# A change to a kernel

A Trainium2 kernel in Tile for eight cores. Each change is traced through the code before it is run; then its result is given, and at the end why.

## The inputs

From the reference program:

~~~python
kernel_name = 'mk_xattn_ffn_d2_seqx_r4_faa24a'
~~~

The reference program's inputs, by name, type and shape, before any split over the cores:

~~~text
x: bfloat16 [4, 512, 512]
ctx_512: bfloat16 [4, 512, 128]
L0_xattn_W_k: bfloat16 [128, 128]
L0_xattn_b_k: bfloat16 [128]
L0_xattn_ln_gamma: bfloat16 [512]
L0_xattn_ln_beta: bfloat16 [512]
L0_ffn_router_w: bfloat16 [16, 512]
L0_ffn_e_bias: bfloat16 [16]
L0_ffn_gate_up_proj: bfloat16 [16, 384, 512]
L0_ffn_down_proj: bfloat16 [16, 512, 192]
L0_ffn_shared_gate_w: bfloat16 [192, 512]
L0_ffn_shared_up_w: bfloat16 [192, 512]
L0_ffn_shared_down_w: bfloat16 [512, 192]
L1_xattn_Wq: bfloat16 [512, 512]
L1_xattn_Wkv_expand: bfloat16 [1024, 128]
L1_xattn_Wout: bfloat16 [512, 512]
L1_ffn_W1: bfloat16 [2048, 512]
L1_ffn_W2: bfloat16 [512, 2048]
~~~

## The kernel

This version passes the check below.

~~~python
import concourse.bass as bass
from concourse import mybir
F32 = mybir.dt.float32
BF = mybir.dt.bfloat16
I16 = mybir.dt.int16
ALU = mybir.AluOpType
ACTF = mybir.ActivationFunctionType
AX = mybir.AxisListType
ENG = mybir.EngineType
P = 128
NG = 8
ON_ACT = set()
NS = 4
F, L = 1, 0
ORDER = """
kv pr hF hF kv hL pr hF hL hL hF nb hL pr pr pr hF pr hL pr pr hF sdm rt g1 pr g0 pr d1 pr hF g2 hF d0 F8 F8
hF F8 F8 hF hL F0 F0 F0 g3 F1 F1 F1 F2 F0 d3 F2 F1 d2 F2 F0 d4 g4 g5 F1 F2 F3 F3 d5 F3 hL hL F2 hL L8 F3 hL mk
L8 L8 g6 F3 L0 L0 L0 L0 L1 L1 L1 L8 L1 F4 F4 F4 F5 F5 L0 F5 d7 F6 L2 L2 F6 F6 F4 F5 g7 L1 F4 L2 F5 F7 F7 F6 d6
L2 F7 F6 L3 L3 F7 L3 F7 L4 L4 L3 L2 L4 L5 eF L5 L5 aF L4 aF L3 L6 L6 L5 L6 L7 L6 L4 L7 L7 aF aF L5 L7 aF aF w2
L6 aF L7 eL pr aF aF aF w2 w2 aF aF aF aF aF aF aF aF aF aF aF aL pr aF aF aF aF aF aF pr aL aF aF aF aF aF aF
aF aL vF aF aF aF aL vF aF aF aF aF aF aL aL aF aF vF vF aF vF aF aL aL aL aL aL aL aL aL vF aL aL aL aL aL aL
aL aL vF aL aL aL vF aL aL aL aL vF vF aL aL aL aL aL aF aL aL aL aL aL aL aF vL fF aL vL fF aL vL vL fF fF vL
vL fF aL fF fF aL fF fF fL fL w2 nF fF fF nF fL fL nF fF nF fF sF fL fL fL fL fL fL fL fL nL nL nL nL fL nL nL
nL nL fL sL
"""
def input_shard_spec():
    return {
        "x": (("core_a", "core_b"), None, None),
        "ctx_512": (("core_a", "core_b"), None, None),
    }
def kernel(tc, ins, outs):
    nc = tc.nc
    out = outs[0][:, :, :]
    x_d = ins["x"][:, :, :]
    ctx_d = ins["ctx_512"][:, :, :]
    pid = nc.partition_id()
    par = pid % 2
    from contextlib import ExitStack
    with ExitStack() as st:
        W = st.enter_context(tc.sbuf_pool(name="w", bufs=1))
        WB = st.enter_context(tc.sbuf_pool(name="wb", bufs=1))
        S = st.enter_context(tc.sbuf_pool(name="s", bufs=2))
        R3 = st.enter_context(tc.sbuf_pool(name="r3", bufs=3))
        PS = st.enter_context(tc.psum_pool(name="ps", bufs=5))
        PA = st.enter_context(tc.psum_pool(name="pa", bufs=3))
        st.enter_context(tc.manual_schedule())
        def mm_ps(shape, dt=F32):
            return PS.tile(shape, dt, name="mm", tag="mm")
        def dmaT(dst, src):
            return nc.sync.dma_start_transpose(out=dst, in_=src)
        nat2 = WB.tile([P, 3072], BF, name="nat2", tag="guT", bufs=NG)
        ctxn = nat2[:, 0:512].rearrange("p (t k) -> p t k", k=P)
        Wkn = nat2[:, 512:640]
        sdn = nat2[:, 640:1408].rearrange("p (t k) -> p t k", k=192)
        rn = nat2[0:16, 1408:1920]
        g_row = nat2[:, 1920:2432]
        b_row = nat2[:, 2432:2944]
        nc.sync.dma_start(out=ctxn, in_=ctx_d[0].rearrange("(t p) k -> p t k", p=P))
        nc.sync.dma_start(out=Wkn, in_=ins["L0_xattn_W_k"][:, :])
        nat = WB.tile([P, 3, 1024], BF, name="nat", tag="guT", bufs=NG)
        sgn = nat[0:96, 1, :].rearrange("p (t k) -> p t k", k=512)
        nc.sync.dma_start(out=sgn, in_=ins["L0_ffn_shared_gate_w"][:, :].rearrange("(t p) k -> p t k", p=96))
        sun = nat[0:96, 2, :].rearrange("p (t k) -> p t k", k=512)
        nc.sync.dma_start(out=sun, in_=ins["L0_ffn_shared_up_w"][:, :].rearrange("(t p) k -> p t k", p=96))
        nc.sync.dma_start(out=sdn, in_=ins["L0_ffn_shared_down_w"][:, :].rearrange("(p t) k -> p t k", p=P))
        nc.sync.dma_start(out=rn, in_=ins["L0_ffn_router_w"][:, :])
        x_bf = W.tile([P, 2, 512], BF, name="x_bf")
        xv = x_d.rearrange("b (s i h) d -> i (b h) s d", s=2, h=2)
        for s in (F, L):
            nc.scalar.dma_start(out=x_bf[:, s, :], in_=xv[:, bass.ds(par, 1), s, :].rearrange("i o d -> i (o d)"))
        Wkvn = nat[:, 0, :].rearrange("p (t k) -> p t k", k=P)
        nc.scalar.dma_start(out=Wkvn, in_=ins["L1_xattn_Wkv_expand"][:, :].rearrange("(p t) k -> p t k", p=P))
        warm = W.tile([P, 1], F32, name="warm")
        nc.vector.memset(warm[:], 0.0)
        warm2 = W.tile([P, 1], F32, name="warm2")
        nc.scalar.activation(out=warm2[:], in_=warm[:], func=ACTF.Exp)
        ident = W.tile([P, P], BF, name="ident")
        nc.gpsimd.memset(ident[:], 1.0)
        nc.gpsimd.affine_select(out=ident[:], in_=ident[:], compare_op=ALU.is_equal, fill=0.0, base=0,
                                pattern=[[-1, P]], channel_multiplier=1)
        nc.gpsimd.dma_start(out=g_row, in_=ins["L0_xattn_ln_gamma"][:].unsqueeze(0).to_broadcast([P, 512]))
        nc.gpsimd.dma_start(out=b_row, in_=ins["L0_xattn_ln_beta"][:].unsqueeze(0).to_broadcast([P, 512]))
        eb_bf = W.tile([P, 16], BF, name="eb_bf")
        nc.gpsimd.dma_start(out=eb_bf[:], in_=ins["L0_ffn_e_bias"][:].unsqueeze(0).to_broadcast([P, 16]))
        gu_d = ins["L0_ffn_gate_up_proj"][:, :, :]
        dn_d = ins["L0_ffn_down_proj"][:, :, :].rearrange("e h i -> (e h) i")
        guT, dT, dR = [], [], []
        for p in range(8):
            g = WB.tile([P, 4, 768], BF, name="guT", tag="guT", bufs=NG)
            dmaT(g[:], gu_d[2 * p : 2 * p + 2].rearrange("e r k -> (e r) k"))
            guT.append(g)
            if p % 2 == 0:
                rows = dn_d[1024 * p : 1024 * p + 2048]
                dd = WB.tile([P, 2, 2048], BF, name="dT", tag="dT", bufs=4)
                dmaT(dd[:, 0:1, :], rows[:, 0:128])
                dmaT(dd[:, 1:2, :], rows[:, 64:192])
                for k in range(2):
                    dT.append(dd[:, 0, 1024 * k : 1024 * k + 1024])
                    dR.append(dd[:, 1, 1024 * k : 1024 * k + 1024])
        WqT = W.tile([P, 4, 512], BF, name="WqT")
        dmaT(WqT[:], ins["L1_xattn_Wq"][:, :])
        WoT = W.tile([P, 4, 512], BF, name="WoT")
        dmaT(WoT[:], ins["L1_xattn_Wout"][:, :])
        W1T = W.tile([P, 4, 2048], BF, name="W1T")
        for k in range(4):
            dmaT(W1T[:, :, 512 * k : 512 * k + 512], ins["L1_ffn_W1"][512 * k : 512 * k + 512, :])
        W2P = []
        def load_w2(k):
            t = WB.tile([P, 6, 512], BF, name="W2p", tag="guT", bufs=NG)
            dmaT(t[:, 0:4, :], ins["L1_ffn_W2"][:, 512 * k : 512 * k + 512])
            W2P.append(t)
        mhalf = W.tile([P, 1], F32, name="mhalf")
        nc.gpsimd.memset(mhalf[:], -0.5)
        one = W.tile([P, 1], BF, name="one")
        nc.gpsimd.memset(one[:], 1.0)
        wm = W.tile([P, 260], F32, name="wm")
        nc.gpsimd.memset(wm[:], 0.0)
        nc.gpsimd.affine_select(out=wm[:], in_=wm[:], compare_op=ALU.is_ge, fill=1e30, base=1,
                                pattern=[[-1, 260]], channel_multiplier=2)
        mask = W.tile([P, 512], F32, name="mask")
        nc.gpsimd.memset(mask[:, 0:256], 0.0)
        V = W.tile([P, 4, 16, 33], BF, name="V")
        nc.vector.memset(V[:], 1.0)
        def rpow(dst, src):
            nc.gpsimd.tensor_tensor(out=dst, in0=src, in1=mhalf[:], op=ALU.pow)
        def ln_stats(src, nm, mul):
            bs = S.tile([P, 6], F32, name="bs", tag=nm + "bs")
            nc.vector.bn_stats(out=bs[:], in_=src)
            mv = S.tile([P, 2], F32, name="mv", tag=nm + "mv")
            nc.vector.bn_aggr(out=mv[:], in_=bs[:])
            ve = S.tile([P, 1], F32, name="ve", tag=nm + "ve")
            c = 1.0 / (mul * mul)
            nc.vector.tensor_scalar(out=ve[:], in0=mv[:, 1:2], scalar1=c, scalar2=1e-5 * c, op0=ALU.mult, op1=ALU.add)
            rs = S.tile([P, 1], F32, name="rs", tag=nm + "rs")
            rpow(rs[:], ve[:])
            return mv, rs
        def norm(dst, src, mv, rs, nm):
            if nm in ON_ACT:
                nb = S.tile([P, 1], F32, name="nb")
                nc.vector.scalar_tensor_tensor(out=nb[:], in0=mv[:, 0:1], scalar=-1.0, in1=rs[:], op0=ALU.mult, op1=ALU.mult)
                nc.scalar.activation(out=dst, in_=src, func=ACTF.Identity, bias=nb[:], scale=rs[:])
            else:
                nc.vector.tensor_scalar(out=dst, in0=src, scalar1=mv[:, 0:1], scalar2=rs[:], op0=ALU.subtract, op1=ALU.mult)
        def ev(nm):
            return nc.scalar.copy if nm in ON_ACT else nc.vector.tensor_copy
        def transp_mm(src):
            tp = mm_ps([P, 4, P], BF)
            for c in range(4):
                nc.tensor.transpose(tp[:, c, :], src[:, c * P : (c + 1) * P], ident[:])
            return tp
        def transp_ev(tp, nm, eng):
            dst = S.tile([P, 4, P], BF, name="xT", tag="l2xT" if nm == "l2" else "xT")
            eng(out=dst[:], in_=tp[:])
            return dst
        def transp(src, nm, eng=None):
            tp = transp_mm(src)
            dst = S.tile([P, 4, P], BF, name="xT", tag="l2xT" if nm == "l2" else "xT")
            (eng or nc.vector.tensor_copy)(out=dst[:], in_=tp[:])
            return dst
        cwT = W.tile([P, 5, P], BF, name="cwT")
        ctxT = cwT[:, 0:4, :].rearrange("p t j -> p (t j)")
        WkT = cwT[:, 4, :]
        kvc = W.tile([P, 4, P], BF, name="kvc")
        kvcT = W.tile([P, 512], BF, name="kvcT")
        eb_row = W.tile([P, 16], F32, name="eb_row")
        rT = W.tile([P, 4, 16], BF, name="rT")
        def g_kv():
            tp = mm_ps([P, 5, P], BF)
            for t in range(4):
                nc.tensor.transpose(tp[:, t, :], ctxn[:, t, :], ident[:])
            nc.tensor.transpose(tp[:, 4, :], Wkn, ident[:])
            ms = mm_ps([P, 1])
            for t in range(4):
                nc.tensor.matmul(ms[:], lhsT=ctxn[:, t, :], rhs=one[:], start=(t == 0), stop=(t == 3))
            nc.vector.tensor_copy(out=cwT[:], in_=tp[:])
            mn = W.tile([P, 1], F32, name="mn")
            nc.vector.tensor_scalar(out=mn[:], in0=ms[:], scalar1=-1.0 / 512, scalar2=None, op0=ALU.mult)
            mhi = W.tile([P, 1], BF, name="mhi")
            nc.vector.tensor_copy(out=mhi[:], in_=mn[:])
            mlo = W.tile([P, 1], BF, name="mlo")
            nc.vector.tensor_tensor(out=mlo[:], in0=mn[:], in1=mhi[:], op=ALU.subtract)
            yield
            kvp = mm_ps([P, 4, P])
            for t in range(4):
                nc.tensor.matmul(kvp[:, t, :], lhsT=cwT[:, t, :], rhs=WkT, start=True, stop=False)
                nc.tensor.matmul(kvp[:, t, :], lhsT=mhi[:].to_broadcast([P, P]), rhs=WkT, start=False, stop=False)
                nc.tensor.matmul(kvp[:, t, :], lhsT=mlo[:].to_broadcast([P, P]), rhs=WkT, start=False, stop=True)
            nc.scalar.copy(out=kvc[:], in_=kvp[:])
            mk = mm_ps([P, 1])
            nc.tensor.matmul(mk[:], lhsT=WkT, rhs=mhi[:], start=True, stop=False)
            nc.tensor.matmul(mk[:], lhsT=WkT, rhs=mlo[:], start=False, stop=True)
            kvtp = mm_ps([P, 512])
            nc.tensor.matmul(kvtp[:], lhsT=WkT, rhs=ctxT, start=True, stop=True)
            mks = W.tile([P, 1], F32, name="mks")
            nc.vector.tensor_copy(out=mks[:], in_=mk[:])
            nc.vector.tensor_scalar(out=kvcT[:], in0=kvtp[:], scalar1=mks[:], scalar2=None, op0=ALU.add)
            yield
        x1, x2, x3, xT2, cwbs, acc = [None] * 2, [None] * 2, [None] * 2, [None] * 2, [None] * 2, [None] * 2
        def xt0(s):
            tp = mm_ps([P, 4, P], BF)
            for c in range(4):
                nc.tensor.transpose(tp[:, c, :], x_bf[:, s, c * P : (c + 1) * P], ident[:])
            t = S.tile([P, 4, P], BF, name="xT")
            nc.vector.tensor_copy(out=t[:], in_=tp[:])
            return t
        ve0 = [None, None]
        def x_var(s):
            bs = S.tile([P, 6], F32, name="bs0")
            nc.vector.bn_stats(out=bs[:], in_=x_bf[:, s, :])
            mv = S.tile([P, 2], F32, name="mv0")
            nc.vector.bn_aggr(out=mv[:], in_=bs[:])
            ve0[s] = S.tile([P, 1], F32, name="ve0")
            nc.vector.tensor_scalar(out=ve0[s][:], in0=mv[:, 1:2], scalar1=512e-6, scalar2=512e-11, op0=ALU.mult, op1=ALU.add)
        def g_head(s):
            xT = xt0(s)
            yield
            x_var(s)
            yield
            op_ = mm_ps([P, P])
            for c in range(4):
                nc.tensor.matmul(op_[:], lhsT=kvc[:, c, :], rhs=xT[:, c, :], start=(c == 0), stop=(c == 3))
            oT = S.tile([P, P], BF, name="oT")
            nc.vector.tensor_scalar(out=oT[:], in0=op_[:], scalar1=-1.0, scalar2=None, op0=ALU.mult)
            z = mm_ps([P, 512])
            nc.tensor.matmul(z[:], lhsT=oT[:], rhs=kvcT[:], start=True, stop=True)
            junk = S.tile([P, 512], BF, name="junk")
            ssq = S.tile([P, 1], F32, name="ssq")
            nc.scalar.activation(out=junk[:], in_=z[:], func=ACTF.Square, accum_out=ssq[:])
            yield
            ve2 = S.tile([P, 1], F32, name="ve2")
            nc.vector.scalar_tensor_tensor(out=ve2[:], in0=ssq[:], scalar=1.0 / 512, in1=ve0[s][:], op0=ALU.mult, op1=ALU.add)
            cf = S.tile([P, 1], F32, name="cf")
            rpow(cf[:], ve2[:])
            yield
            u = R3.tile([P, 512], F32, name="u", tag="sm", bufs=NS)
            nc.vector.scalar_tensor_tensor(out=u[:], in0=z[:], scalar=cf[:], in1=g_row, op0=ALU.mult, op1=ALU.mult)
            mx = S.tile([P, 1], F32, name="mx0")
            nc.vector.tensor_tensor_reduce(out=u[:], in0=u[:], in1=b_row, scale=1.0, scalar=3e38, op0=ALU.add, op1=ALU.min, accum_out=mx[:])
            es = S.tile([P, 1], F32, name="es0")
            nc.scalar.activation(out=u[:], in_=u[:], func=ACTF.Exp, bias=mx[:], scale=-1.0, accum_out=es[:])
            yield
            ri = S.tile([P, 1], F32, name="ri0")
            nc.vector.reciprocal(out=ri[:], in_=es[:])
            x1[s] = W.tile([P, 512], F32, name="xr", tag=f"xr{s}", bufs=2)
            nc.vector.scalar_tensor_tensor(out=x1[s][:], in0=u[:], scalar=ri[:], in1=x_bf[:, s, :], op0=ALU.mult, op1=ALU.add)
            mv, rs = ln_stats(x1[s][:], "l2", 1.0)
            yield
            xn = S.tile([P, 512], BF, name="xn")
            nc.vector.tensor_scalar(out=xn[:], in0=x1[s][:], scalar1=mv[:, 0:1], scalar2=rs[:], op0=ALU.subtract, op1=ALU.mult)
            xT2[s] = transp(xn[:], "l2", nc.vector.tensor_copy if s == F else nc.scalar.copy)
            yield
            xnf = R3.tile([P, 512], F32, name="xnf", tag="sm", bufs=NS)
            nc.vector.tensor_scalar(out=xnf[:], in0=x1[s][:], scalar1=mv[:, 0:1], scalar2=rs[:], op0=ALU.subtract, op1=ALU.mult)
            xlo = S.tile([P, 512], BF, name="xlo", tag="junk")
            nc.vector.tensor_tensor(out=xlo[:], in0=xnf[:], in1=xn[:], op=ALU.subtract)
            yield
            xloT = transp(xlo[:], "l2lo", nc.scalar.copy)
            lg = mm_ps([P, 16])
            for c in range(8):
                l = xT2[s] if c < 4 else xloT
                nc.tensor.matmul(lg[:], lhsT=l[:, c % 4, :], rhs=rT[:, c % 4, :], start=(c == 0), stop=(c == 7))
            en = S.tile([P, 16], F32, name="en")
            nc.scalar.activation(out=en[:], in_=lg[:], func=ACTF.Exp, scale=-1.0)
            yield
            nc.vector.tensor_scalar(out=en[:], in0=en[:], scalar1=1.0, scalar2=None, op0=ALU.add)
            sc = S.tile([P, 16], F32, name="sc")
            nc.vector.reciprocal(out=sc[:], in_=en[:])
            sel = S.tile([P, 16], F32, name="sel")
            nc.vector.tensor_tensor(out=sel[:], in0=sc[:], in1=eb_row, op=ALU.add)
            m8 = S.tile([P, 8], F32, name="m8")
            nc.vector.max(out=m8[:], in_=sel[:])
            nc.vector.tensor_copy(out=m8[:, 4:8], in_=m8[:, 0:4])
            sel2 = S.tile([P, 16], F32, name="sel2")
            nc.vector.match_replace(out=sel2[:], in_to_replace=m8[:], in_values=sel[:], imm_value=-3e38)
            msk = S.tile([P, 16], F32, name="msk")
            nc.vector.tensor_tensor(out=msk[:], in0=sel2[:], in1=sel[:], op=ALU.not_equal)
            ws = S.tile([P, 16], F32, name="ws")
            wsum = S.tile([P, 1], F32, name="wsum")
            nc.vector.tensor_tensor_reduce(out=ws[:], in0=msk[:], in1=sc[:], scale=1.0, scalar=1e-20, op0=ALU.mult, op1=ALU.add, accum_out=wsum[:])
            wr = S.tile([P, 1], F32, name="wr")
            nc.vector.reciprocal(out=wr[:], in_=wsum[:])
            cwb = S.tile([P, 16], BF, name="cwb")
            nc.vector.tensor_scalar(out=cwb[:], in0=ws[:], scalar1=wr[:], scalar2=0.5, op0=ALU.mult, op1=ALU.mult)
            cwbs[s] = cwb
            yield
        sgT = W.tile([P, 4, 192], BF, name="sgT")
        suT = W.tile([P, 4, 192], BF, name="suT")
        sd0 = W.tile([P, 512], BF, name="sd0")
        sd1 = W.tile([P, 512], BF, name="sd1")
        KT = W.tile([P, 4, 512], BF, name="KT")
        WkvT = W.tile([P, 1024], BF, name="WkvT")
        def g_prep():
            for src, dst in ((sgn, sgT), (sun, suT)):
                tp = mm_ps([P, 4, 192], BF)
                for c in range(4):
                    for t in range(2):
                        nc.tensor.transpose(tp[:, c, 96 * t : 96 * t + 96], src[:, t, c * P : (c + 1) * P], ident[0:96, 0:96])
                nc.scalar.copy(out=dst[:], in_=tp[:])
                yield
            for lo, dst in ((0, sd0), (64, sd1)):
                tp = mm_ps([P, 4, P], BF)
                for t in range(4):
                    nc.tensor.transpose(tp[:, t, :], sdn[:, t, lo : lo + 128], ident[:])
                nc.scalar.copy(out=dst[:].rearrange("p (i t) -> p t i", t=4), in_=tp[:])
                yield
            for k in range(2):
                tp = mm_ps([P, 4, P], BF)
                for t in range(4):
                    nc.tensor.transpose(tp[:, t, :], Wkvn[:, 4 * k + t, :], ident[:])
                nc.scalar.copy(out=WkvT[:].rearrange("p (i t) -> p t i", t=8)[:, 4 * k : 4 * k + 4, :], in_=tp[:])
                yield
            for c in range(4):
                kp = mm_ps([P, 512])
                nc.tensor.matmul(kp[:], lhsT=WkvT[:, c * P : (c + 1) * P], rhs=ctxT, start=True, stop=True)
                nc.scalar.copy(out=KT[:, c, :], in_=kp[:])
                yield
            for kt in range(4):
                vp = mm_ps([P, 16, 32])
                nc.tensor.matmul(vp[:].rearrange("p h d -> p (h d)"), lhsT=cwT[:, kt, :], rhs=WkvT[:, 512:1024], start=True, stop=True)
                nc.scalar.copy(out=V[:, kt, :, 0:32], in_=vp[:])
                yield
        rem = [None] * 8
        def load_rem_g(p):
            rm = WB.tile([P, 4, 2, P], BF, name="rem", tag="rem", bufs=8)
            gv = guT[p][:].rearrange("k c (e g f) -> k c e g f", e=2, g=2)
            for o in range(2):
                nc.gpsimd.tensor_copy(out=rm[:, :, o, :].rearrange("k c (e f) -> k c e f", e=2), in_=gv[:, :, :, o, 128:192])
            rem[p] = rm
        def load_rem_d(p):
            nc.gpsimd.tensor_copy(out=dR[p][0:64, 512:1024], in_=dR[p][64:128, 0:512])
        def load_rem(p):
            load_rem_g(p)
            load_rem_d(p)
        def gate_up(s, p):
            n = 2 if p == 8 else 3
            gp = mm_ps([P, n, P])
            up = mm_ps([P, n, P])
            gv = guT[p][:].rearrange("k c (e f) -> k c e f", e=2) if p < 8 else None
            for dst, o in ((gp, 0), (up, 192)):
                for m in range(n):
                    for c in range(4):
                        if p == 8:
                            l = (sgT if o == 0 else suT)[:, c, m * 64 : m * 64 + 128]
                        else:
                            l = gv[:, c, m, o : o + 128] if m < 2 else rem[p][:, c, o // 192, :]
                        nc.tensor.matmul(dst[:, m, :], lhsT=l, rhs=xT2[s][:, c, :], start=(c == 0), stop=(c == 3))
            return gp, up
        def g_unit(s, p):
            gp, up = gate_up(s, p)
            yield "gu"
            n = 2 if p == 8 else 3
            th = R3.tile([P, 3, P], F32, name="th", tag="sm", bufs=NS)
            nc.scalar.activation(out=th[:, 0:n, :], in_=gp[:], func=ACTF.Tanh, scale=0.5)
            yield "th"
            w = R3.tile([P, 3, P], BF, name="wt")
            t = R3.tile([P, 3, P], BF, name="t")
            if p == 8:
                nc.vector.tensor_scalar(out=w[:, 0:n, :], in0=th[:, 0:n, :], scalar1=0.5, scalar2=0.5, op0=ALU.mult, op1=ALU.add)
                nc.vector.tensor_tensor(out=t[:, 0:n, :], in0=w[:, 0:n, :], in1=gp[:], op=ALU.mult)
                h = R3.tile([P, 3, P], BF, name="h")
                nc.vector.tensor_tensor(out=h[:, 0:n, :], in0=t[:, 0:n, :], in1=up[:], op=ALU.mult)
            else:
                cp = mm_ps([P, 2, P])
                for m in range(2):
                    cw = cwbs[s][:, 2 * p + m : 2 * p + m + 1]
                    nc.tensor.matmul(cp[:, m, :], lhsT=cw.to_broadcast([P, P]), rhs=ident[:], start=True, stop=True)
                cb = R3.tile([P, 3, P], BF, name="cb")
                nc.scalar.copy(out=cb[:, 0:2, :], in_=cp[:])
                nc.scalar.copy(out=cb[0:64, 2, :], in_=cp[0:64, 0, :])
                nc.scalar.copy(out=cb[64:128, 2, :], in_=cp[64:128, 1, :])
                yield "cb"
                nc.vector.tensor_tensor(out=t[:], in0=cb[:], in1=gp[:], op=ALU.mult)
                nc.vector.tensor_tensor(out=w[:], in0=t[:], in1=up[:], op=ALU.mult)
                h = R3.tile([P, 3, P], BF, name="h")
                nc.vector.scalar_tensor_tensor(out=h[:], in0=th[:], scalar=1.0, in1=w[:], op0=ALU.add, op1=ALU.mult)
            yield "glue"
            down(s, p, h, p == 8, p == 7)
            yield "dn"
        def down(s, p, h, first, last):
            if first:
                acc[s] = PA.tile([P, 512], F32, name="acc", tag="acc")
            n = 2 if p == 8 else 3
            for m in range(n):
                if p == 8:
                    r = (sd0 if m == 0 else sd1)[:]
                else:
                    r = dT[p][:, m * 512 : (m + 1) * 512] if m < 2 else dR[p][:, 512:1024]
                nc.tensor.matmul(acc[s][:], lhsT=h[:, m, :], rhs=r, start=(first and m == 0), stop=(last and m == n - 1))
        def moe_end(s):
            x2[s] = W.tile([P, 512], F32, name="xr", tag=f"xr{s}", bufs=2)
            nc.vector.tensor_tensor(out=x2[s][:], in0=acc[s][:], in1=x1[s][:], op=ALU.add)
        SC = 32.0 ** -0.5
        avs, g_avs = [None, None], [None, None]
        def g_attn(s):
            nk = 256 * (s + 1)
            nkt = 2 * (s + 1)
            moff = 256 * (1 - s)
            per = 4 // (s + 1)
            mv, rs = ln_stats(x2[s][:], "l3", 1.0)
            yield "ln"
            xn = S.tile([P, 512], BF, name="xn")
            norm(xn[:], x2[s][:], mv, rs, f"l3x{s}")
            yield "xn"
            tp = transp_mm(xn[:])
            yield "tp"
            xT3 = transp_ev(tp, "l3", ev(f"l3t{s}"))
            yield "xT"
            qp = mm_ps([P, 4, P])
            for f in range(4):
                for c in range(4):
                    nc.tensor.matmul(qp[:, f, :], lhsT=WqT[:, c, f * P : (f + 1) * P], rhs=xT3[:, c, :], start=(c == 0), stop=(c == 3))
            yield "qm"
            qT = S.tile([P, 4, P], BF, name="qT")
            nc.scalar.activation(out=qT[:], in_=qp[:], func=ACTF.Copy, scale=-SC)
            yield "q"
            o = [PA.tile([P, 8, 33], F32, name="o", tag="acc") for _ in range(2)]
            ao = S.tile([P, 16, 32], BF, name="ao", tag="xn")
            def av(j, pT):
                for hh in range(per):
                    hd = per * j + hh
                    for kt in range(nkt):
                        nc.tensor.matmul(o[hd // 8][:, hd % 8, :], lhsT=pT[:, hh * nkt + kt, :], rhs=V[:, kt, hd, :], start=(kt == 0), stop=(kt == nkt - 1))
            def fin(k):
                rr = S.tile([P, 8, 1], F32, name="rr")
                nc.vector.reciprocal(out=rr[:], in_=o[k][:, :, 32:33])
                nc.vector.tensor_tensor(out=ao[:, 8 * k : 8 * k + 8, :], in0=o[k][:, :, 0:32], in1=rr[:].to_broadcast([P, 8, 32]), op=ALU.mult)
            avs[s] = [None] * (16 // per)
            def g_av():
                for j in range(16 // per):
                    av(j, avs[s][j])
                    yield
                    if (per * j + per) % 8 == 0:
                        fin((per * j) // 8)
                        yield
            g_avs[s] = g_av()
            for j in range(16 // per):
                pg = R3.tile([P, 1024], BF, name="pg")
                for hh in range(per):
                    hd = per * j + hh
                    sp = mm_ps([P, 512])
                    r = slice(32 * (hd % 4), 32 * (hd % 4) + 32)
                    nc.tensor.matmul(sp[:, 0:nk], lhsT=qT[r, hd // 4, :], rhs=KT[r, hd // 4, 0:nk], start=True, stop=True)
                    sm = R3.tile([P, 512], F32, name="sm", bufs=NS)
                    mx = R3.tile([P, 1], F32, name="mx")
                    nc.vector.tensor_tensor_reduce(out=sm[:, 0:nk], in0=sp[:, 0:nk], in1=mask[:, moff : moff + nk], scale=1.0,
                                                   scalar=3e38, op0=ALU.add, op1=ALU.min, accum_out=mx[:])
                    yield "m"
                    nc.scalar.activation(out=pg[:, hh * nk : (hh + 1) * nk], in_=sm[:, 0:nk], func=ACTF.Exp, bias=mx[:], scale=-1.0)
                    yield "h"
                pT = R3.tile([P, 8, P], BF, name="pT", bufs=4)
                dmaT(pT[:], pg[:])
                avs[s][j] = pT
                yield "T"
            aoT = transp(ao[:].rearrange("p h d -> p (h d)"), "ao", ev(f"aot{s}"))
            yield "ao"
            yp = mm_ps([P, 512])
            for c in range(4):
                nc.tensor.matmul(yp[:], lhsT=aoT[:, c, :], rhs=WoT[:, c, :], start=(c == 0), stop=(c == 3))
            x3[s] = W.tile([P, 512], F32, name="xr", tag=f"xr{s}", bufs=2)
            nc.vector.tensor_tensor(out=x3[s][:], in0=yp[:], in1=x2[s][:], op=ALU.add)
            yield "out"
        mines = [None, None]
        g_dns = [None, None]
        def g_ffn(s):
            mv, rs = ln_stats(x3[s][:], "l4", 10.0)
            yield "ln"
            xn = S.tile([P, 512], BF, name="xn")
            norm(xn[:], x3[s][:], mv, rs, f"l4x{s}")
            yield "xn"
            tp = transp_mm(xn[:])
            yield "tp"
            xT4 = transp_ev(tp, "l4", ev(f"l4t{s}"))
            yield "xT"
            fo = PA.tile([P, 512], F32, name="fo", tag="acc")
            nh = 1 if s == F else 2
            hw = 512 // nh
            pend = []
            def g_dn():
                for h in range(nh):
                    c = slice(hw * h, hw * h + hw)
                    for g in range(4):
                        for k in range(4):
                            f = 4 * g + k
                            nc.tensor.matmul(fo[:, c], lhsT=pend[g][:, k, :], rhs=W2P[f // 4][:, f % 4, c], start=(f == 0), stop=(f == 15))
                        yield
            g_dns[s] = g_dn()
            for g in range(4):
                fp = mm_ps([P, 4, P])
                for k in range(4):
                    f = 4 * g + k
                    for c in range(4):
                        nc.tensor.matmul(fp[:, k, :], lhsT=W1T[:, c, f * P : (f + 1) * P], rhs=xT4[:, c, :], start=(c == 0), stop=(c == 3))
                q = R3.tile([P, 4, P], I16, name="q", bufs=4)
                nc.vector.tensor_scalar(out=q[:], in0=fp[:], scalar1=32767.0, scalar2=-32768.0, op0=ALU.min, op1=ALU.max)
                yield "up"
                a = R3.tile([P, 4, P], BF, name="a", bufs=4)
                nc.scalar.activation(out=a[:], in_=q[:], func=ACTF.Gelu_apprx_tanh, scale=0.1)
                pend.append(a)
                yield "g"
            mines[s] = []
            for h in range(nh):
                c = slice(hw * h, hw * h + hw)
                mines[s].append(W.tile([P, hw], BF, name=f"mine{s}{h}"))
                nc.vector.tensor_tensor(out=mines[s][h][:], in0=fo[:, c], in1=x3[s][:, c], op=ALU.add)
                yield "end"
        def send(s):
            n = len(mines[s])
            w = 512 // n
            every = WB.tile([P, n, 8, w], BF, name="every", tag="dT", bufs=4)
            with tc.collective(replica_groups=[list(range(8))], shared_outs=[every[:]], sems=n) as cc:
                incs = [cc.remote_dma_broadcast_einops(every[:, h], mines[s][h][:], remote_sem=cc.sems[h], repeat="R p f -> S p R f")
                        for h in range(n)]
                for h in range(n):
                    cc.wait_inc(cc.sems[h], incs[h], acquire=[every[:, h]])
            if n == 1:
                ov = out.rearrange("b (s i h) d -> s i b (h d)", s=2, h=2)[s]
                nc.sync.dma_start(out=ov, in_=every[:, 0].rearrange("p (b h) d -> p b (h d)", h=2))
            else:
                ov = out.rearrange("b (s i h) d -> s h i b d", s=2, h=2)[s]
                for h in range(n):
                    for k, q in enumerate((nc.sync, nc.scalar)):
                        q.dma_start(out=ov[k][:, :, w * h : w * h + w], in_=every[:, h].rearrange("p (b h) d -> p h b d", h=2)[:, k])
        def once(f, *a):
            f(*a)
            yield
        def rt():
            nc.vector.tensor_copy(out=eb_row[:], in_=eb_bf[:])
            rp = mm_ps([P, 4, 16], BF)
            for c in range(4):
                nc.tensor.transpose(rp[:, c, :], rn[:, c * P : (c + 1) * P], ident[0:16, 0:16])
            nc.vector.tensor_copy(out=rT[:], in_=rp[:])
        def g_w2():
            for k in range(4):
                load_w2(k)
                yield
        T = {
            "kv": g_kv(),
            "pr": g_prep(),
            "w2": g_w2(),
            "rt": once(rt),
            "nb": once(lambda: nc.vector.tensor_scalar(out=b_row, in0=b_row, scalar1=-1.0, scalar2=None, op0=ALU.mult)),
            "mk": once(lambda: nc.vector.tensor_copy(out=mask[:, 256:512], in_=wm[:, bass.ds(1 - par, 256)])),
            "sdm": once(lambda: nc.gpsimd.memset(sd1[0:64, :], 0.0)),
        }
        for s, n in ((F, "F"), (L, "L")):
            T["h" + n] = g_head(s)
            T["a" + n] = g_attn(s)
            T["f" + n] = g_ffn(s)
            T["e" + n] = once(moe_end, s)
            T["s" + n] = once(send, s)
            for p in range(9):
                T[n + str(p)] = g_unit(s, p)
        for p in range(8):
            T["g%d" % p] = once(load_rem_g, p)
            T["d%d" % p] = once(load_rem_d, p)
        for w in ORDER.split():
            if w[0] == "v":
                next(g_avs["LF".index(w[1])])
            elif w[0] == "n" and w != "nb":
                next(g_dns["LF".index(w[1])])
            else:
                next(T[w])
~~~

## The check

Each version is built for the chip and then run in the instruction-level simulator with its race detector on. The run must end, and the outputs must be finite and agree with the reference within bounds. A version can fail by a data race, a semaphore race, a deadlock, NaN or inf, wrong values, a read of memory that it has not written, or a refusal by the build. The simulator fills memory that was never written with NaN and refuses most reads of bytes that still belong to an earlier tile. Tile gives a tile its slot at its first write; tiles of one tag take their slots in the order in which the code first writes them, while other ready work may be reordered; a deadlock over slots is found when the kernel is built.

## Change 1, to the kernel above

~~~diff
--- before.py
+++ after.py
@@ -13,15 +13,14 @@
 NS = 4
 F, L = 1, 0
 ORDER = """
-kv pr hF hF kv hL pr hF hL hL hF nb hL pr pr pr hF pr hL pr pr hF sdm rt g1 pr g0 pr d1 pr hF g2 hF d0 F8 F8
-hF F8 F8 hF hL F0 F0 F0 g3 F1 F1 F1 F2 F0 d3 F2 F1 d2 F2 F0 d4 g4 g5 F1 F2 F3 F3 d5 F3 hL hL F2 hL L8 F3 hL mk
-L8 L8 g6 F3 L0 L0 L0 L0 L1 L1 L1 L8 L1 F4 F4 F4 F5 F5 L0 F5 d7 F6 L2 L2 F6 F6 F4 F5 g7 L1 F4 L2 F5 F7 F7 F6 d6
-L2 F7 F6 L3 L3 F7 L3 F7 L4 L4 L3 L2 L4 L5 eF L5 L5 aF L4 aF L3 L6 L6 L5 L6 L7 L6 L4 L7 L7 aF aF L5 L7 aF aF w2
-L6 aF L7 eL pr aF aF aF w2 w2 aF aF aF aF aF aF aF aF aF aF aF aL pr aF aF aF aF aF aF pr aL aF aF aF aF aF aF
-aF aL vF aF aF aF aL vF aF aF aF aF aF aL aL aF aF vF vF aF vF aF aL aL aL aL aL aL aL aL vF aL aL aL aL aL aL
-aL aL vF aL aL aL vF aL aL aL aL vF vF aL aL aL aL aL aF aL aL aL aL aL aL aF vL fF aL vL fF aL vL vL fF fF vL
-vL fF aL fF fF aL fF fF fL fL w2 nF fF fF nF fL fL nF fF nF fF sF fL fL fL fL fL fL fL fL nL nL nL nL fL nL nL
-nL nL fL sL
+kv pr hF hF kv hL pr hF hL hL hF nb hL pr pr hF hL pr pr hF sdm rt g1 pr g0 pr pr hF g2 hF F8 F8 hF F8 F8 hF
+hL F0 F0 F0 g3 F1 F1 F1 F2 F0 F2 F1 F2 F0 g4 g5 F1 F2 F3 F3 F3 hL hL F2 hL L8 F3 hL mk L8 L8 g6 F3 L0 L0 L0 L0
+L1 L1 L1 L8 L1 F4 F4 F4 F5 F5 L0 F5 F6 L2 L2 F6 F6 F4 F5 g7 L1 F4 L2 F5 F7 F7 F6 L2 F7 F6 L3 L3 F7 L3 F7 L4 L4
+L3 L2 L4 L5 eF L5 L5 aF L4 aF L3 L6 L6 L5 L6 L7 L6 L4 L7 L7 aF aF L5 L7 aF aF w2 L6 aF L7 eL pr aF aF aF w2 w2
+aF aF aF aF aF aF aF aF aF aF aF aL pr aF aF aF aF aF aF pr aL aF aF aF aF aF aF aF aL vF aF aF aF aL vF aF aF
+aF aF aF aL aL aF aF vF vF aF vF aF aL aL aL aL aL aL aL aL vF aL aL aL aL aL aL aL aL vF aL aL aL vF aL aL aL
+aL vF vF aL aL aL aL aL aF aL aL aL aL aL aL aF vL fF aL vL fF aL vL vL fF fF vL vL fF aL fF fF aL fF fF fL fL
+w2 nF fF fF nF fL fL nF fF nF fF sF fL fL fL fL fL fL fL fL nL nL nL nL fL nL nL nL nL fL sL
 """
 def input_shard_spec():
     return {
@@ -68,8 +67,6 @@
         xv = x_d.rearrange("b (s i h) d -> i (b h) s d", s=2, h=2)
         for s in (F, L):
             nc.scalar.dma_start(out=x_bf[:, s, :], in_=xv[:, bass.ds(par, 1), s, :].rearrange("i o d -> i (o d)"))
-        Wkvn = nat[:, 0, :].rearrange("p (t k) -> p t k", k=P)
-        nc.scalar.dma_start(out=Wkvn, in_=ins["L1_xattn_Wkv_expand"][:, :].rearrange("(p t) k -> p t k", p=P))
         warm = W.tile([P, 1], F32, name="warm")
         nc.vector.memset(warm[:], 0.0)
         warm2 = W.tile([P, 1], F32, name="warm2")
@@ -93,10 +90,15 @@
                 rows = dn_d[1024 * p : 1024 * p + 2048]
                 dd = WB.tile([P, 2, 2048], BF, name="dT", tag="dT", bufs=4)
                 dmaT(dd[:, 0:1, :], rows[:, 0:128])
-                dmaT(dd[:, 1:2, :], rows[:, 64:192])
+                for e in range(2):
+                    for k in range(2):
+                        r0 = 1024 * k + 512 * e
+                        dmaT(dd[64 * e : 64 * e + 64, 1:2, 512 * k : 512 * k + 512], rows[r0 : r0 + 512, 128:192])
                 for k in range(2):
                     dT.append(dd[:, 0, 1024 * k : 1024 * k + 1024])
-                    dR.append(dd[:, 1, 1024 * k : 1024 * k + 1024])
+                    dR.append(dd[:, 1, 512 * k : 512 * k + 512])
+        WkvT = W.tile([P, 1024], BF, name="WkvT")
+        dmaT(WkvT[:].unsqueeze(1), ins["L1_xattn_Wkv_expand"][:, :])
         WqT = W.tile([P, 4, 512], BF, name="WqT")
         dmaT(WqT[:], ins["L1_xattn_Wq"][:, :])
         WoT = W.tile([P, 4, 512], BF, name="WoT")
@@ -288,7 +290,6 @@
         sd0 = W.tile([P, 512], BF, name="sd0")
         sd1 = W.tile([P, 512], BF, name="sd1")
         KT = W.tile([P, 4, 512], BF, name="KT")
-        WkvT = W.tile([P, 1024], BF, name="WkvT")
         def g_prep():
             for src, dst in ((sgn, sgT), (sun, suT)):
                 tp = mm_ps([P, 4, 192], BF)
@@ -302,12 +303,6 @@
                 for t in range(4):
                     nc.tensor.transpose(tp[:, t, :], sdn[:, t, lo : lo + 128], ident[:])
                 nc.scalar.copy(out=dst[:].rearrange("p (i t) -> p t i", t=4), in_=tp[:])
-                yield
-            for k in range(2):
-                tp = mm_ps([P, 4, P], BF)
-                for t in range(4):
-                    nc.tensor.transpose(tp[:, t, :], Wkvn[:, 4 * k + t, :], ident[:])
-                nc.scalar.copy(out=WkvT[:].rearrange("p (i t) -> p t i", t=8)[:, 4 * k : 4 * k + 4, :], in_=tp[:])
                 yield
             for c in range(4):
                 kp = mm_ps([P, 512])
@@ -326,18 +321,13 @@
             for o in range(2):
                 nc.gpsimd.tensor_copy(out=rm[:, :, o, :].rearrange("k c (e f) -> k c e f", e=2), in_=gv[:, :, :, o, 128:192])
             rem[p] = rm
-        def load_rem_d(p):
-            nc.gpsimd.tensor_copy(out=dR[p][0:64, 512:1024], in_=dR[p][64:128, 0:512])
-        def load_rem(p):
-            load_rem_g(p)
-            load_rem_d(p)
         def gate_up(s, p):
             n = 2 if p == 8 else 3
             gp = mm_ps([P, n, P])
             up = mm_ps([P, n, P])
             gv = guT[p][:].rearrange("k c (e f) -> k c e f", e=2) if p < 8 else None
-            for dst, o in ((gp, 0), (up, 192)):
-                for m in range(n):
+            for ms in (range(2), range(2, n)):
+                for dst, o, m in [(d, o, m) for d, o in ((gp, 0), (up, 192)) for m in ms]:
                     for c in range(4):
                         if p == 8:
                             l = (sgT if o == 0 else suT)[:, c, m * 64 : m * 64 + 128]
@@ -384,7 +374,7 @@
                 if p == 8:
                     r = (sd0 if m == 0 else sd1)[:]
                 else:
-                    r = dT[p][:, m * 512 : (m + 1) * 512] if m < 2 else dR[p][:, 512:1024]
+                    r = dT[p][:, m * 512 : (m + 1) * 512] if m < 2 else dR[p]
                 nc.tensor.matmul(acc[s][:], lhsT=h[:, m, :], rhs=r, start=(first and m == 0), stop=(last and m == n - 1))
         def moe_end(s):
             x2[s] = W.tile([P, 512], F32, name="xr", tag=f"xr{s}", bufs=2)
@@ -552,7 +542,6 @@
                 T[n + str(p)] = g_unit(s, p)
         for p in range(8):
             T["g%d" % p] = once(load_rem_g, p)
-            T["d%d" % p] = once(load_rem_d, p)
         for w in ORDER.split():
             if w[0] == "v":
                 next(g_avs["LF".index(w[1])])
~~~

### Trace

1. The hunks, in order.
 - ORDER loses `d0` to `d7` and two `pr` tokens.
 - The scalar-queue load of `Wkvn` into `nat[:, 0, :]` goes.
 - Each `dd` plane 1 is now written by four `dmaT` calls of 64 columns instead of one of 128, and `dR` becomes a 512-wide slice.
 - `WkvT` is now created after the `guT` loop and filled by one `dmaT` on the sync queue. Its old creation and its two PE transpose groups in `g_prep` go.
 - `load_rem_d` and `load_rem` go.
 - `gate_up` runs m = 0, 1 for gp and up, then m = 2 for both.
 - `down` reads `dR[p]` whole.
 - The `d` entries of T go.

2. ORDER against the generators. `g_prep` now yields 2 (sgT, suT) + 2 (sd0, sd1) + 4 (KT) + 4 (V) = 12 times. The new ORDER has `pr` nine times up to `g0 pr pr`, once after `eL`, and twice among the `aF` tokens: 12. No `next` overruns, and no `d` token is left without an entry. The last V slice is written at pr 12, ahead of the first `vF`, which reads kt 0 to 3. `sdm` comes after pr 6 while sd1 is written at pr 4, so the zeroing still follows the copy. This closes.

3. The remainder data. For p = 0, `rows` is 2048 rows: k = 0 is p, k = 1 is p + 1, and e is the expert inside the pair.
 - With k = 1, e = 1, r0 = 1536. Source `rows[1536:2048, 128:192]` goes to `dd[64:128, 1:2, 512:1024]`, and `dR[1]` is `dd[:, 1, 512:1024]`.
 - With k = 1, e = 0, r0 = 1024 and the destination is partitions 0 to 63 of the same columns.
 - In `g_unit`, slot 2 of cb takes partitions 0:64 from expert 0 and 64:128 from expert 1, so the contraction rows agree. The old `dR[p][:, 512:1024]` held the same after its copy.
 - Columns 1024 to 2047 of plane 1 are written by nobody and read by nobody, since the two slices end at 1024.
 The values close.

4. Are the 64-column transposes legal? The source is [512, 64] bf16 and the destination [64, 1, 512]. The Trainium skill's DMA page asks for HWDGE, an SBUF destination, 2-byte data and a partition count that is a multiple of 16. It adds that a DRAM input with free dim below 128 can fall back to a rearranged access pattern, inefficient but working. At one element per descriptor a call makes 32768 descriptors; over 16 engines that is 2048 each, below 65,535. Whether the builder takes this fallback with the middle size-1 dim is not in the printed lines. A refusal stays possible but is not shown.

5. `WkvT[:].unsqueeze(1)` is [128, 1, 1024], and the source [1024, 128] has the same form as `dmaT(dd[:, 0:1, :], rows[:, 0:128])`. Old layout: `dst` viewed `p (i t) -> p t i` with t = 8, so column 8i + t holds source row 8i + t, which is natural order. The new transpose gives the same order. The K half 0:512 and V half 512:1024 are read as before. Values close; its time of arrival is the open question.

6. `gate_up` in PSUM. gp and up each hold 3 x 128 fp32 = 1536 bytes, one bank each. Every group runs its four c matmuls from start to stop before another group begins in that bank. When gp m = 2 starts, only the bits of finished groups are cleared and their data stay. For p = 8, `range(2, 2)` is empty and m = 0, 1 are covered. This closes.

7. What does the sync queue do before `WkvT`? Tag `guT` has `bufs=NG` = 8. First writes in order: nat2 (1), nat (2), guT[0] to guT[5] (3 to 8). The loop's guT[6] and guT[7] are the ninth and tenth tiles, so both need earlier tiles released. The ones available first are nat2 and nat, since guT[0] to guT[5] are read by the much later F and L units. The new `dmaT(WkvT[:].unsqueeze(1), ...)` is written after the loop, behind both. By the skill's DMA page, a semaphore wait of a DMA is held by the issuing sequencer; and if SP keeps its written order, a blocked guT[6] or guT[7] holds everything behind it on SP.

8. What does nat2's release need? Its readers are ctxn and Wkn (`kv`), sdn (pr 3, 4), g_row and b_row (`hF`, `hL` step 5, and `nb`) and `rn`, read by `nc.tensor.transpose(rp[:, c, :], rn[:, c * P : (c + 1) * P], ...)` in `rt`. nat is read at pr 1 and pr 2 only, now that Wkvn is gone, so nat is freed early and nat2 is the late one.

9. The PE order, from the new ORDER: kv pr1 hF1 hF2 kv hL1 pr2 hF3 hL2 hL3 hF4 nb hL4 pr3 pr4 hF5 hL5 **pr5 pr6** hF6 sdm **rt**. Pr 5 and pr 6 are now KT c = 0 and 1: `nc.tensor.matmul(kp[:], lhsT=WkvT[:, c * P : (c + 1) * P], ...)`. They precede `rt` on the tensor engine. Both step-5 reads of g_row and b_row precede pr 5, so `rn` alone is left outstanding.

10. Does this form a cycle? Pr 5 waits for the `WkvT` DMA. That DMA sits on SP behind the second of guT[6] and guT[7], which needs nat2's slot. nat2 needs the `rn` transposes of `rt`, and those sit on PE behind pr 5. Every edge is a printed line plus queue order.

11. Was the cycle there before? Formerly pr 5 and pr 6 transposed `Wkvn`, loaded by the scalar queue into nat, and KT read their result. No PE instruction ahead of `rt` needed anything behind guT[6] on SP: `kv` uses ctxn and Wkn, and the heads use x_bf. The edge is new.

12. Could reordering break it? If ready work could overtake on SP, `WkvT` has its own slot in pool W and no dependency, so it could go first. The kernel, however, enters `tc.manual_schedule()` and spells out each engine's order in ORDER, with tokens such as `w2` placed to time single sync transposes. That indicates each queue keeps written order. The code of that mode is left out, so this link is a reading and not a certainty.

13. The rest: the first `dT` tiles use four slots of four and the two `every` tiles reuse them after the last reads of dd. The removed gpsimd copies take along only their own waits. The race suspicion finds no new pair: all transposes remain on the sync queue.

14. Weighing. The slot cycle SP guT[6]/guT[7] → nat2 → `rt` → pr 5 → `WkvT` → SP is met on every run if queues keep written order, and the build would report it. Second is a refusal of the 64-column transposes. A pass needs `WkvT` to overtake the blocked loads. The forecast is a deadlock.

Verdict before the run: it deadlocks (chance of passing: 24 in 100).

### Result

The version deadlocked.

~~~text
concourse.bass_interp.DeadlockException: Deadlock detected!
Tile guT_181 (needed by I-182, InstDmaTransposeAnt from kernel.py::49) is waiting for a slot of tag 'guT' (without tag= or offset=, a tile's tag is its name) of pool 'wb' (bufs=8); all of that tag's slots are held by guT_143, guT_151, guT_153, guT_161, guT_163, guT_171, guT_173, nat2_121.
If the tiles on a line above must be live at the same time, raise bufs= for their tag or give some of them another tag.
Core 0, ins I-184, InstDmaTransposeAnt from kernel.py::49 deadlocked waiting for instruction I-182, InstDmaTransposeAnt from kernel.py::49 to start in instruction I-184
Core 0, ins I-186, InstDmaTransposeAnt from kernel.py::49 deadlocked waiting for instruction I-184, InstDmaTransposeAnt from kernel.py::49 to start in instruction I-186
Core 0, ins I-361, InstMatmult from kernel.py::309 deadlocked waiting for instruction I-184, InstDmaTransposeAnt from kernel.py::49 to complete in instruction I-361
Core 0, ins I-362, InstTensorCopy from kernel.py::310 deadlocked waiting for instruction I-361, InstMatmult from kernel.py::309 to complete in instruction I-362
Core 0, ins I-364, InstMatmult from kernels/tile_own_2ceb1dce806
~~~

## Trying a fix

Steps 7 to 10 hold. guT_181 (I-182) is guT[7], since seven guT tiles and nat2_121 hold the slots; I-184 is the `WkvT` transpose behind it, and I-361 is the KT matmul ahead of `rt`. The cut message leaves I-364 unfinished. `WkvT` must be queued before the loop.

~~~diff
--- before.py
+++ after.py
@@ -82,4 +82,6 @@
         gu_d = ins["L0_ffn_gate_up_proj"][:, :, :]
         dn_d = ins["L0_ffn_down_proj"][:, :, :].rearrange("e h i -> (e h) i")
+        WkvT = W.tile([P, 1024], BF, name="WkvT")
+        dmaT(WkvT[:].unsqueeze(1), ins["L1_xattn_Wkv_expand"][:, :])
         guT, dT, dR = [], [], []
         for p in range(8):
@@ -98,6 +100,4 @@
                     dT.append(dd[:, 0, 1024 * k : 1024 * k + 1024])
                     dR.append(dd[:, 1, 512 * k : 512 * k + 512])
-        WkvT = W.tile([P, 1024], BF, name="WkvT")
-        dmaT(WkvT[:].unsqueeze(1), ins["L1_xattn_Wkv_expand"][:, :])
         WqT = W.tile([P, 4, 512], BF, name="WqT")
         dmaT(WqT[:], ins["L1_xattn_Wq"][:, :])
~~~

Ahead of the loop the `WkvT` transpose waits for no `guT` slot, so the KT matmuls run, `rt` reads `rn`, and nat2 frees its slot for guT[7]. Pool W holds the same tiles and all transposes stay on one queue. What remains is a fault the deadlock hid, chiefly in the 64-column transposes into partitions 64 to 127. Their build got as far as I-182, which speaks for a pass. Chance of passing: 86 in 100.

The patched version passed the check.

The run confirms that the slot cycle is gone and that the forecast held; it did not cover a chip. The patch cures the fault and keeps the whole change, though every transpose of the `guT` loop is now queued behind `WkvT`. "must be queued before the loop" is too strong: ahead of guT[7]'s transpose already breaks the edge, as would moving `pr` 5 and 6 behind `rt`. No hunk was tested alone.

## Why change 1 failed

The deciding rule has two halves, and the message shows both on the sync queue: a tile's first write needs a free slot of its tag, and here, under `tc.manual_schedule()`, the queue keeps its written order. In a queue that keeps its written order, a load that needs no slot itself still waits behind one that does. Before the change, `WkvT` was filled from `Wkvn`, loaded by the scalar queue, so no tensor work ahead of `rt` hung on the refill.

On a chip. The build stops while the instructions are being ordered, so no program exists and nothing reaches a chip.

The trace in hindsight. The forecast before the first run was right, and by the real cause. Steps 7 to 10 decided it and hold: ten tiles for eight slots, `rn` as the last reader of nat2, and `pr` 5 ahead of `rt`. Recounted, the 12 `pr` tokens, the slot order and 32768 / 16 = 2048 hold.

Step 12 rested on the left-out code of `manual_schedule()`; I-184 waiting for I-182 to start settles that the sync queue kept its order. The cut message does not show the `rt` transposes waiting behind I-361, so that last link is read from ORDER; the patched run agrees with it. Step 4 left open a refusal of the 64-column transposes; the patched version keeps them and passes, so the build accepts them and the values agree. The descriptor fallback remains a guess.

To carry over. When a load moves behind a refill of a rotating tag on its queue, list the readers and writers of the tile whose slot that refill needs, and check that none of them waits, for data or in its engine's order, on a consumer of the moved load.
